# A change to a kernel

A Trainium2 kernel in raw Bass. Each change is traced through the code before it is run; then its result is given, and at the end why.

## The inputs

The reference program's inputs, by name, type and shape:

~~~text
x: float32 [32, 64, 256]
ctx_2048: float32 [32, 64, 256]
L0_xattn_gamma: float32 [64]
L0_xattn_beta: float32 [64]
L0_xattn_Wq: float32 [512, 64]
L0_xattn_bq: float32 [512]
L0_xattn_Wkv: float32 [1024, 64]
L0_xattn_bkv: float32 [1024]
L0_xattn_Wo: float32 [64, 512]
L0_xattn_bo: float32 [64]
L1_xattn_ln1_w: float32 [256]
L1_xattn_ln1_b: float32 [256]
L1_xattn_ln2_w: float32 [256]
L1_xattn_ln2_b: float32 [256]
L1_xattn_maa_x: float32 [256]
L1_xattn_maa_w: float32 [256]
L1_xattn_maa_k: float32 [256]
L1_xattn_maa_v: float32 [256]
L1_xattn_maa_r: float32 [256]
L1_xattn_maa_g: float32 [256]
L1_xattn_maa_w1: float32 [256, 160]
L1_xattn_maa_w2: float32 [5, 32, 256]
L1_xattn_time_decay: float32 [256]
L1_xattn_decay_w1: float32 [256, 64]
L1_xattn_decay_w2: float32 [64, 256]
L1_xattn_faaaa: float32 [32, 8, 1]
L1_xattn_Wr: float32 [256, 256]
L1_xattn_Wk: float32 [256, 256]
L1_xattn_Wv: float32 [256, 256]
L1_xattn_Wg: float32 [256, 256]
L1_xattn_Wo: float32 [256, 256]
L1_xattn_gn_w: float32 [256]
L1_xattn_gn_b: float32 [256]
L1_xattn_fmaa_k: float32 [256]
L1_xattn_fmaa_r: float32 [256]
L1_xattn_fWk: float32 [256, 256]
L1_xattn_fWr: float32 [256, 256]
L1_xattn_fWv: float32 [256, 256]
~~~

## The kernel

This version passes the check below. Parts that the changes do not touch are left out, as marked.

~~~python
import numpy as np
import concourse.bass as bass
from concourse import mybir
from concourse.alu_op_type import AluOpType as ALU
from contextlib import ExitStack
FP32 = mybir.dt.float32
FR = mybir.dt.float32r
ACT = mybir.ActivationFunctionType
B, L, C = 32, 64, 256
P = 128
PAIRS = B // 2
CC = 64
HP = 4
UNITS = 2 * HP
QT = C // P
VW = CC + 1
G = 8
GROUPS = B // G
GT = G * L
TT = GT // P
CT = C // P
HS = 8
MAA = 5
MD = 32
DD = 64
EPS = 1e-5
VECTORS = ["ln1_w", "ln1_b", "ln2_w", "ln2_b", "maa_x", "maa_w", "maa_k", "maa_v", "maa_r", "maa_g",
           "time_decay", "faaaa", "gn_w", "gn_b", "fmaa_k", "fmaa_r"]
SQUARES = ["Wr", "Wk", "Wv", "Wg", "Wo", "fWk", "fWr", "fWv"]
FIELDS0 = [("wqn", HP * P), ("wkn", HP * P), ("wvn", HP * P), ("wqb", HP * P), ("wo", HP * CC), ("bv", HP),
           ("gamma", 1), ("beta", 1), ("bo", 1), ("mean64", P), ("pick", 2 * P), ("ident", P)]
FIELDS = [*[(n, CT) for n in VECTORS],
# ... lines 33 to 35 left out
def offsets(fields):
    at, out = 0, {}
    for name, width in fields:
        out[name] = (at, width)
        at += width
    return out, at
OFF, WIDTH = offsets(FIELDS)
OFF0, WIDTH0 = offsets(FIELDS0)
def build(nc, x, xs, ctxs, params, params0, shift, state, out):
    es = ExitStack()
    with es:
        def sb(name, shape):
            return es.enter_context(nc.sbuf_tensor(name, shape, FP32))
        def sem(name):
            return es.enter_context(nc.semaphore(name))
        params_sb = sb("params_sb", [P, WIDTH])
        def par(name, *dims):
            at, width = OFF[name]
            v = params_sb[:, at:at + width]
            if len(dims) == 2:
                v = v.rearrange("p (a b) -> p a b", a=dims[0])
            return v
        banks = [es.enter_context(nc.psum_tensor(f"bank{b}", [P, 512], FP32)) for b in range(8)]
        X = sb("X", [P, PAIRS, C])
# ... lines 60 to 66 left out
def buffers(build_layer):
    def run(nc, *args):
        with ExitStack() as es:
            build_layer(nc, lambda name, shape, dtype=FP32: es.enter_context(nc.sbuf_tensor(name, shape, dtype)),
                        *args)
    return run
@buffers
def layer0(nc, sb, sem, ident, banks, X, shift_sb, state_sb, eps, params_sb, x, xs, ctxs, params, params0, shift,
           state):
    p0 = sb("params0_sb", [P, WIDTH0])
    def par0(name, *dims):
        at, width = OFF0[name]
        t = p0[:, at:at + width]
        return t.rearrange("p (a b) -> p a b", a=dims[0]) if dims else t
# ... lines 81 to 83 left out
    H = 2 * HP
    SCALE = CC ** -0.5
# ... lines 86 to 101 left out
    x2 = [sb(f"x2_{s}", [P, C], FR) for s in range(2)]
# ... lines 103 to 117 left out
    def heads(bank):
        return bank[:, :].rearrange("p (h n) -> p h n", h=HP)
    def z_half(parity):
        return banks[4 + parity][:, 0:HP * CC].rearrange("p (h c) -> p h c", h=HP)
# ... lines 122 to 161 left out
    ITEMS = {0: [("qq", 0)], 1: [("qq", 1), ("z", 0)], 2: [("qq", 2), ("z", 1)], 3: [("qq", 3)]}
    TURN = {("qq", 0): 0, ("qq", 1): 1, ("z", 0): 2, ("qq", 2): 3, ("z", 1): 4, ("qq", 3): 5}
    def bank_of(item):
        return misc[TURN[item] % 2]
    U = HP
    LAST = U * B
    with nc.Block() as block:
# ... lines 169 to 173 left out
            def load(n, par):
                for half in range(2):
                    rows = slice(CC * half, CC * half + CC)
                    sp.dma_start(xd[par][rows, :], xs[bass.ds(n, 1), :, :]).then_inc(sample_loaded[par], 16)
                    sp.dma_start(cd[par][rows, :], ctxs[bass.ds(n, 1), :, :]).then_inc(sample_loaded[par], 16)
# ... lines 179 to 191 left out
        def _(pool):
            def wait_apart(semaphore, value):
                pool.wait_ge(semaphore, value)
                pool.sem_inc(pool_went, 1)
            def prepare(n, par, loads):
                wait_apart(sample_loaded[par], 64 * loads)
                nc.gpsimd.tensor_scalar(c1[par][:, :], cd[par][:, :], 1.0, 0.0, ALU.mult, ALU.add)\
                    .then_inc(rounded, 1)
                pool.wait_ge(rounded, n + 1)
                nc.gpsimd.tensor_tensor(c2[par][:, :], cd[par][:, :], c1[par][:, :].bitcast(FP32), ALU.subtract)\
                    .then_inc(prepared, 1)
                wait_apart(xn_ready, n + 1)
                nc.gpsimd.tensor_scalar(x1[par][:, :], xn[:, :], 1.0, 0.0, ALU.mult, ALU.add).then_inc(x_hi, 1)
            def normalise(g, u):
                s = u % 2
                wait_apart(recip_ready, g + 1)
                for h in range(2):
                    for q in range(QT):
                        n = 2 * h + q
                        row = probs[:, s, h, q, :]
                        nc.gpsimd.tensor_scalar(row, row, recip[:, s, n:n + 1], 1.0, ALU.mult, ALU.mult)\
                            .then_inc(norm_ready, 1)
# ... lines 214 to 216 left out
            def body(i, last):
                for s in range(2):
                    for v in range(U):
                        g = 2 * U * i + (U * s + v)
                        if not last or U * s + v + 1 < 2 * U:
                            normalise(g + 1, v + 1)
                        if v == 2 and not last:
                            prepare(2 * i + (s + 2), s, i + 2)
# ... lines 225 to 228 left out
        def _(dve):
            def shape3(bank):
                return bank[:, :].rearrange("p (a n) -> p a n", a=2)
# ... lines 232 to 248 left out
            dve.wait_ge(gn_offsets, 1)
            nc.vector.tensor_tensor(spread[:, :], offset[:, :], offset[:, :], ALU.mult).then_inc(gn_offsets, 1)
            dve.wait_ge(gn_offsets, 2)
            nc.vector.tensor_tensor(spread[:, :], spread[:, :], var, ALU.add).then_inc(gn_offsets, 1)
            dve.wait_ge(gn_rstd, 1)
            nc.vector.tensor_scalar(gn_scale[:, :], rstd[:, :], par0("gamma"), None, ALU.mult).then_inc(gn_affine, 1)
            dve.wait_ge(gn_affine, 1)
            nc.vector.tensor_tensor(shift_neg[:, :], gn_scale[:, :], misc[0][:, B:2 * B], ALU.mult)\
# ... lines 257 to 261 left out
            def affine(n, par, loads):
                dve.wait_ge(sample_loaded[par], 64 * loads)
                nc.vector.tensor_scalar(xn[:, :], xd[par][:, :], gn_scale[:, bass.ds(n, 1)],
                                        gn_shift[:, bass.ds(n, 1)], ALU.mult, ALU.add).then_inc(xn_ready, 1)
            def lower_part(n, par):
                dve.wait_ge(x_hi, n + 1)
                nc.vector.tensor_tensor(x2[par][0:CC, :], xn[0:CC, :], x1[par][0:CC, :].bitcast(FP32), ALU.subtract)\
                    .then_inc(x_parts, 1)
                dve.wait_ge(x_parts, n + 1)
# ... lines 271 to 273 left out
            for b in range(2):
# ... lines 275 to 281 left out
                nc.vector.tensor_tensor(wz[CC:P, b::2, :], z_half(b)[CC:P], wz[CC:P, b::2, :].bitcast(FP32),
                                        ALU.subtract).then_inc(split, 1)
            nc.vector.tensor_tensor(out_bias[:, :], par0("bo"), banks[7][:, 0:1], ALU.add).then_inc(split, 1)
            dve.wait_ge(split, 7)
            dve.sem_inc(weights_ready, 1)
            def row_max(g, u):
                s = u % 2
                dve.wait_ge(scores_ready, g + 1)
                for h in range(2):
                    ins = nc.vector.tensor_reduce(neg_max[:, s, 2 * h:2 * h + 2], shape3(scores[s][h]),
                                                  mybir.AxisListType.X, ALU.max, negate=True)
                ins.then_inc(max_ready, 1)
            def invert_sums(g, u):
                s = u % 2
                dve.wait_ge(probs_ready, 4 * g + 4)
                nc.vector.reciprocal(recip[:, s, :], sums[:, s, :]).then_inc(recip_ready, 1)
            def copy_pT(g, h):
                dve.wait_ge(turned_ready, 2 * g + (h + 1))
                nc.vector.tensor_copy(pT[:, h, :, :], shape3(turned)).then_inc(pT_ready, 1)
            def take_lo(n, v):
                dve.wait_ge(qq_hi, U * n + (v + 1))
                bank = bank_of(("qq", v))
                slot = qq[CC:P, v, :, :]
                nc.vector.tensor_tensor(slot, shape3(bank)[CC:P], slot.bitcast(FP32), ALU.subtract)\
                    .then_inc(qq_ready, 1)
# ... lines 307 to 312 left out
            def take_output(m, s):
                dve.wait_ge(acc_ready, m + 1)
                nc.vector.tensor_copy(o[:, :, s * CC:(s + 1) * CC], acc[s]).then_inc(o_ready, 1)
            def add_residual(i):
                dve.wait_ge(out_ready, i + 1)
                xi = X[:, bass.ds(i, 1), :].rearrange("p a n -> p (a n)")
                nc.vector.scalar_tensor_tensor(xi, out_T, out_bias[:, 0:1], xi, ALU.add, ALU.add)\
                    .then_inc(residual_added, 1)
# ... lines 321 to 348 left out
        @block.scalar
        def _(act):
            act.dma_start(p0[:, :], params0).then_inc(loaded_params0, 16)
            act.wait_ge(eps_set, 1)
            act.wait_ge(gn_vars, 1)
            nc.scalar.activation(rstd[:, :], misc[0][:, 2 * B:3 * B], ACT.Ln, bias=eps[:, 0:1]).then_inc(gn_log, 1)
            act.wait_ge(gn_log, 1)
            nc.scalar.activation(rstd[:, :], rstd[:, :], ACT.Exp, scale=-0.5).then_inc(gn_rstd, 1)
            act.wait_ge(folded, 1)
            for b in range(2):
                nc.scalar.activation(w1[:, b::2, :], heads(banks[b]), ACT.Copy, scale=SCALE).then_inc(hi_split, 1)
                nc.scalar.activation(w2[:, b::2, :], heads(banks[2 + b]), ACT.Copy, scale=SCALE).then_inc(hi_split, 1)
                nc.scalar.copy(wz[:, b::2, :], z_half(b)).then_inc(hi_split, 1)
            def exps(g, u):
                s = u % 2
                act.wait_ge(max_ready, g + 1)
                for h in range(2):
                    if h == 1 and not isinstance(g, int) or h == 1 and g >= 2:
                        act.wait_ge(turned_ready, 2 * (g - 1))
                    for q in range(QT):
                        n = 2 * h + q
                        nc.scalar.activation(probs[:, s, h, q, :], scores[s][h][:, q * C:(q + 1) * C], ACT.Exp,
                                             bias=neg_max[:, s, n:n + 1], accum_out=sums[:, s, n:n + 1])\
                            .then_inc(probs_ready, 1)
            def take(n, par, item):
                kind, v = item
                bank = bank_of(item)
                if kind == "qq":
                    act.wait_ge(qq_full, U * n + (v + 1))
                    nc.scalar.copy(qq[:, v, :, :], bank[:, :].rearrange("p (a n) -> p a n", a=2)).then_inc(qq_hi, 1)
                else:
                    act.wait_ge(z_full, QT * n + (v + 1))
                    nc.scalar.copy(z[par][:, v, :], bank[:, :]).then_inc(z_ready, 1)
            for v in range(U):
# ... lines 383 to 401 left out
        def _(pe):
# ... lines 403 to 426 left out
            ins.then_inc(folded, 1)
            def product(n, par, item):
                kind, v = item
                bank = bank_of(item)
                first = isinstance(n, int) and n == 0
                if item == ("qq", 0) and not first:
                    pe.wait_ge(z_ready, QT * (n - 1) + 2)
                if item == ("qq", 1) and not first:
                    pe.wait_ge(qq_ready, U * (n - 1) + 4)
                if item == ("z", 0):
                    pe.wait_ge(qq_ready, U * n + 1)
                if item == ("qq", 2):
                    pe.wait_ge(qq_ready, U * n + 2)
                if item == ("z", 1):
                    pe.wait_ge(z_ready, QT * n + 1)
                if item == ("qq", 3):
                    pe.wait_ge(qq_ready, U * n + 3)
                if v == 0:
                    pe.wait_ge(prepared, n + 1)
                    pe.wait_ge(x_parts, n + 1)
                if kind == "qq":
                    for h in range(2):
                        out = bank[:, h * C:(h + 1) * C]
                        nc.tensor.matmul(out, w1[:, 2 * v + h, :], x1[par][:, :], start=True, stop=False)
                        ins = nc.tensor.matmul(out, w2[:, 2 * v + h, :], x2[par][:, :], start=False, stop=True)
                    ins.then_inc(qq_full, 1)
                else:
                    cols = slice(v * P, (v + 1) * P)
                    nc.tensor.matmul(bank[:, :], c1[par][:, cols], wz[:, :, :], start=True, stop=False)
                    nc.tensor.matmul(bank[:, :], c2[par][:, cols], wz[:, :, :], start=False, stop=True)\
                        .then_inc(z_full, 1)
# ... lines 458 to 468 left out
            def turn(g, v, h):
                pe.wait_ge(norm_ready, 4 * g + (2 * h + 2))
                pe.wait_ge(pT_ready, 2 * g + (h + 1))
                for k in range(QT):
                    for q in range(QT):
                        ins = nc.tensor.transpose(turned[:, k * C + q * P:k * C + q * P + P],
                                                  probs[:, v % 2, h, q, k * P:(k + 1) * P], ident)
                ins.then_inc(turned_ready, 1)
            def attend(g, s, v, h):
                pe.wait_ge(pT_ready, 2 * g + (h + 2))
                for k in range(QT):
                    for q in range(QT):
                        head = 2 * v + h
                        ins = nc.tensor.matmul(acc[s][:, q, :], pT[:, h, k, q * P:(q + 1) * P],
                                               z[s][:, k, head * CC:(head + 1) * CC],
                                               start=head == 0 and k == 0 and q == 0,
                                               stop=head == H - 1 and k == QT - 1, skip_group_check=True)
                return ins
# ... lines 487 to 521 left out
            def turn_out(i):
                pe.wait_ge(o_ready, 2 * i + 2)
                for q in range(QT):
                    ins = nc.tensor.transpose(out_T[:, q * P:(q + 1) * P], o[:, q, :], ident)
                ins.then_inc(out_ready, 1)
# ... lines 527 to 533 left out
def layer1(nc, sb, sem, par, ident, banks, X, shift_sb, state_sb, eps, out):
# ... lines 535 to 538 left out
    W = {n: par(n, CT, C) for n in SQUARES}
    vec = {n: par(n) for n in VECTORS}
    class Norm:
        def __init__(self, name):
# ... lines 543 to 556 left out
            self.diff_done = sem("l1_diff_" + name)
    N1, N2 = Norm("time"), Norm("channel")
    low1 = sb("low1", [P, GT])
    low2 = sb("low2", [MD, GT])
    xj = [sb(f"xj{j}", [P, CT, GT]) for j in range(MAA)]
    xx = xj[MAA - 1]
    dh = sb("dh", [DD, GT])
    we = sb("we", [P, CT, GT])
    wd = sb("wd", [P, CT, G, L])
    r = sb("r", [P, CT, GT])
    k = sb("k", [P, CT, GT])
    v1 = sb("v1", [P, CT, GT])
    vhi = sb("vhi", [P, CT, GT], FR)
    vlo = sb("vlo", [P, CT, GT], FR)
    spread = sb("spread_fr", [P, HS, P], FR)
    g = sb("g", [P, CT, GT])
    qv = sb("qv", [P, CT, GT])
    RING = 3
    VRING = 2
    a = sb("a", [P, RING, G, L])
    s = sb("s", [P, RING, GT])
    rs = sb("rs", [P, RING, GT])
    yc = sb("yc", [P, CT, GT])
    yd = sb("yd", [P, CT, GT])
    sq = sb("sq", [P, CT, GT])
    fx = [sb(f"fx{n}", [P, CT, GT]) for n in range(2)]
    kk = sb("kk", [P, CT, GT])
    rr = sb("rr", [P, CT, GT])
    names = ["go", "const", "xx", "low", "tanh", "mix", "mixt", "xj",
             "proj", "evac", "wdec", "sig", "gate", "vh", "vl", "vb", "a0", "a", "s", "rs", "y", "ruk", "q", "qv", "yc",
             "gm", "yd", "sq", "var", "lnv", "grs", "n1", "n2", "yg", "o", "x2", "fk", "fr", "kk", "kr", "kq", "rr",
             "rg", "f", "fm", "out", "stored"]
    S = {n: sem("l1_" + n) for n in names}
    y_banks = banks[0:2]
    proj_banks = banks[2:6]
    mix_banks = banks[2:4]
    v_banks = banks[4:6]
    c_banks = banks[6:8]
    def grouped(t):
        return t.rearrange("p (b l) -> p b l", b=G)
    def token_tiles(bank):
        return bank.rearrange("p (a n) -> p a n", a=2)
    PROJ = [("dec1", 0), ("k", 0), ("k", 1), ("dec2", 0), ("dec2", 1), ("r", 0), ("r", 1), ("v", 0), ("v", 1),
            ("g", 0), ("g", 1), ("q", 0), ("q", 1)]
    AT = {item: n for n, item in enumerate(PROJ)}
    NP = AT["q", 0]
    NE = AT["g", 0]
    MIX = [(j, c) for j in (0, 1, 3, 2, 4) for c in range(CT)]
    MIX_ORDER = [j for j, c in MIX if c == 1]
    NM = len(MIX)
    SRC = {"dec1": 0, "k": 1, "v": 2, "r": 3, "g": 4}
    MAA_NAMES = ["maa_w", "maa_k", "maa_v", "maa_r", "maa_g"]
    STEPS = [(c, t) for c in range(CT) for t in range(HS)]
    NS = len(STEPS)
    def schedule(engine, between, during):
        between(-2, False, False, True)
        during(-2, False, False, True)
        between(-1, True, False, True)
        during(-1, True, False, True)
# ... lines 616 to 622 left out
    with nc.Block() as block:
        @block.sync
        def _(sp):
            with sp.Fori(0, GROUPS) as i:
                sp.wait_ge(S["out"], 2 * (i + 1))
                sp.dma_start(out[:, bass.ds(i * TT, TT), :], X[:, bass.ds(i * TT, TT), :]).then_inc(S["stored"], 16)
            sp.wait_ge(S["stored"], 16 * GROUPS)
        @block.gpsimd
        def _(pool):
            nc.gpsimd.memset(wd[:, :, :, 0:1], 0.0)
            def state_in(N, i, which):
                for c in range(CT):
                    nc.gpsimd.tensor_copy(N.xa[:, c, :, 0], shift_sb[:, which, c, bass.ds(i * G, G)])\
                        .then_inc(N.state_in, 1)
            def diff(N, i, c):
                pool.wait_ge(N.affine_done, CT * i + c + 1)
                pool.wait_ge(N.state_in, CT * i + c + 1)
                nc.gpsimd.tensor_tensor(grouped(N.sx[:, c, :]), N.xa[:, c, :, 0:L], N.xa[:, c, :, 1:L + 1],
                                        ALU.subtract).then_inc(N.diff_done, 1)
            def first_state(i, n):
                c, t = STEPS[n]
                nc.gpsimd.tensor_copy(a[:, n % RING, :, 0], state_sb[:, c, t, bass.ds(i * G, G)])\
                    .then_inc(S["a0"], 1)
            def weigh(i, n):
                c, t = STEPS[n]
                m = n % RING
                pool.wait_ge(S["s"], NS * i + n + 1)
                if n + RING < NS:
                    first_state(i, n + RING)
                if n >= RING:
                    pool.wait_ge(S["y"], NS * i + (n - RING + 1))
                nc.gpsimd.tensor_tensor(rs[:, m, :], r[:, c, :], s[:, m, :], ALU.mult).then_inc(S["rs"], 1)
            def add_input(i, n):
                j, c = MIX[n]
                pool.wait_ge(S["mixt"], NM * i + n + 1)
                nc.gpsimd.tensor_tensor(grouped(xj[j][:, c, :]), grouped(xj[j][:, c, :]), N1.xa[:, c, :, 1:L + 1],
                                        ALU.add).then_inc(S["xj"], 1)
            def add_output(i, b):
                pool.wait_ge(S["fm"], 2 * i + b + 1)
                xb = X[:, bass.ds(i * TT + 2 * b, 2), :]
                nc.gpsimd.tensor_tensor(xb, token_tiles(rr[:, b, :]), xb, ALU.add).then_inc(S["out"], 1)
            def between(i, project, c, norm):
                pass
            def during(i, recur, chan, mix):
                if recur:
                    for n in range(RING):
                        first_state(i + 1, n)
                if mix:
                    state_in(N1, i + 2, 1)
                if chan:
                    state_in(N2, i, 0)
                if mix:
                    for c in range(CT):
                        diff(N1, i + 2, c)
                for n in range(NS):
                    if recur:
                        weigh(i + 1, n)
                    if chan and n in (3, 4):
                        diff(N2, i, n - 3)
                    if mix and 0 <= n - 7 < NM:
                        add_input(i + 2, n - 7)
                if mix:
                    for n in range(NS - 7, NM):
                        add_input(i + 2, n)
                if chan:
                    for b in range(2):
                        add_output(i, b)
            schedule(pool, between, during)
        @block.vector
        def _(dve):
            nc.vector.tensor_copy(spread[:, :, :], par("spread", HS, P)).then_inc(S["const"], 1)
            def moments(N, i, tile):
                for j in range(TT):
                    nc.vector.bn_stats(N.stat[:, j, :], tile(j)).then_inc(N.stats_done, 1)
                dve.wait_ge(N.stats_done, TT * i + TT)
                dve.sem_inc(S["go"], 1)
                for j in range(TT):
                    nc.vector.bn_aggr(N.mom[:, j, :], N.stat[:, j, :]).then_inc(N.moments_done, 1)
            def normalise(N, i, tile):
                dve.wait_ge(N.rstd_done, i + 1)
                for j in range(TT):
                    nc.vector.tensor_scalar(N.xh[:, j, :], tile(j), N.mom[:, j, 0:1], N.rstd[:, j:j + 1],
                                            ALU.subtract, ALU.mult).then_inc(N.normalised, 1)
            def tiles_of(i):
                return lambda j: X[:, bass.ds(i * TT + j, 1), :].rearrange("p a n -> p (a n)")
            def mixed(dst, N, weight, c, done):
                nc.vector.scalar_tensor_tensor(grouped(dst[:, c, :]), grouped(N.sx[:, c, :]),
                                               vec[weight][:, c:c + 1], N.xa[:, c, :, 1:L + 1],
                                               ALU.mult, ALU.add).then_inc(done, 1)
            def mix_difference(i, n):
                j, c = MIX[n]
                dve.wait_ge(S["mix"], NM * i + n + 1)
                nc.vector.scalar_tensor_tensor(xj[j][:, c, :], mix_banks[n % 2][:, :], vec[MAA_NAMES[j]][:, c:c + 1],
                                               N1.sx[:, c, :], ALU.add, ALU.mult).then_inc(S["mixt"], 1)
            def recur_step(i, n):
                c, t = STEPS[n]
                m = n % RING
                dve.wait_ge(S["vb"], NS * i + n + 1)
                nc.vector.tensor_tensor(a[:, m, :, 1:L], grouped(v_banks[n % VRING][:, :])[:, :, 0:L - 1],
                                        grouped(k[:, c, :])[:, :, 0:L - 1], ALU.mult).then_inc(S["a"], 1)
                dve.wait_ge(S["a"], NS * i + n + 1)
                dve.wait_ge(S["a0"], NS * i + n + 1)
                if n >= RING:
                    dve.wait_ge(S["rs"], NS * i + (n - RING + 1))
                nc.vector.tensor_tensor_scan(s[:, m, :], wd[:, c, :, :].rearrange("p b l -> p (b l)"),
                                             a[:, m, :, :].rearrange("p b l -> p (b l)"), 0.0,
                                             ALU.mult, ALU.add).then_inc(S["s"], 1)
            def between(i, project, chan, norm):
                if chan:
                    for c in range(CT):
                        dve.wait_ge(S["y"], NS * i + (c + 1) * HS)
                        nc.vector.tensor_tensor(yc[:, c, :], y_banks[c][:, :], qv[:, c, :], ALU.add)\
                            .then_inc(S["yc"], 1)
                    for c in range(CT):
                        dve.wait_ge(S["gm"], CT * i + c + 1)
                        nc.vector.tensor_tensor(yd[:, c, :], yc[:, c, :], c_banks[c][:, :], ALU.subtract)\
                            .then_inc(S["yd"], 1)
                if norm:
                    moments(N1, i + 2, tiles_of(i + 2))
                if chan:
                    for c in range(CT):
                        dve.wait_ge(S["grs"], CT * i + c + 1)
                        nc.vector.tensor_tensor(yd[:, c, :], yd[:, c, :], yc[:, c, :], ALU.mult).then_inc(S["n1"], 1)
                    for c in range(CT):
                        dve.wait_ge(S["n1"], CT * i + c + 1)
                        nc.vector.tensor_scalar(yd[:, c, :], yd[:, c, :], vec["gn_w"][:, c:c + 1],
                                                vec["gn_b"][:, c:c + 1], ALU.mult, ALU.add).then_inc(S["n2"], 1)
                    for c in range(CT):
                        dve.wait_ge(S["n2"], CT * i + c + 1)
                        nc.vector.tensor_tensor(yc[:, c, :], yd[:, c, :], g[:, c, :], ALU.mult).then_inc(S["yg"], 1)
                if norm:
                    normalise(N1, i + 2, tiles_of(i + 2))
                if project:
                    for c in range(CT):
                        dve.wait_ge(S["evac"], NE * (i + 1) + (AT["r", c] + 1))
                        nc.vector.scalar_tensor_tensor(qv[:, c, :], k[:, c, :], vec["faaaa"][:, c:c + 1], r[:, c, :],
                                                       ALU.mult, ALU.mult).then_inc(S["ruk"], 1)
                    for c in range(CT):
                        dve.wait_ge(S["vh"], CT * (i + 1) + c + 1)
                        nc.vector.tensor_tensor(vlo[:, c, :], v1[:, c, :], vhi[:, c, :].bitcast(FP32), ALU.subtract)\
                            .then_inc(S["vl"], 1)
                if chan:
                    for b in range(2):
                        dve.wait_ge(S["o"], 2 * i + b + 1)
                        xb = X[:, bass.ds(i * TT + 2 * b, 2), :]
                        nc.vector.tensor_tensor(xb, token_tiles(c_banks[b][:, :]), xb, ALU.add).then_inc(S["x2"], 1)
                    dve.wait_ge(S["x2"], 2 * (i + 1))
                    dve.sem_inc(S["go"], 1)
                    moments(N2, i, tiles_of(i))
                if project:
                    for c in range(CT):
                        dve.wait_ge(S["sig"], CT * (i + 1) + c + 1)
                        nc.vector.tensor_tensor(g[:, c, :], proj_banks[AT["g", c] % 4][:, :], g[:, c, :], ALU.mult)\
                            .then_inc(S["gate"], 1)
                if project:
                    for c in range(CT):
                        dve.wait_ge(S["q"], CT * (i + 1) + c + 1)
                        nc.vector.tensor_tensor(qv[:, c, :], proj_banks[AT["q", c] % 4][:, :], v1[:, c, :], ALU.mult)\
                            .then_inc(S["qv"], 1)
            def during(i, recur, chan, mix):
                if recur:
                    dve.wait_ge(S["wdec"], CT * (i + 2))
                for n in range(NS):
                    if chan and n == 1:
                        normalise(N2, i, tiles_of(i))
                    if mix and n == 2:
                        for c in range(CT):
                            dve.wait_ge(N1.diff_done, CT * (i + 2) + c + 1)
                            mixed(xx, N1, "maa_x", c, S["xx"])
                    if chan and n in (6, 7):
                        for c in range(CT):
                            dve.wait_ge(N2.diff_done, CT * i + c + 1)
                            mixed(fx[n - 6], N2, ("fmaa_k", "fmaa_r")[n - 6], c, S[("fk", "fr")[n - 6]])
                    if recur:
                        recur_step(i + 1, n)
                    if mix and 0 <= n - 6 < NM:
                        mix_difference(i + 2, n - 6)
                if chan:
                    for b in range(2):
                        dve.wait_ge(S["f"], 2 * i + b + 1)
                        dve.wait_ge(S["rg"], 2 * i + b + 1)
                        nc.vector.tensor_tensor(rr[:, b, :], c_banks[b][:, :], rr[:, b, :], ALU.mult)\
                            .then_inc(S["fm"], 1)
            schedule(dve, between, during)
        @block.scalar
        def _(act):
            def log_var(N, i):
                act.wait_ge(N.moments_done, TT * i + TT)
                nc.scalar.activation(N.rstd[:, :], N.mom[:, :, 1], ACT.Ln, bias=eps[:, 0:1]).then_inc(N.log_done, 1)
            def inverse_std(N, i):
                act.wait_ge(N.log_done, i + 1)
                nc.scalar.activation(N.rstd[:, :], N.rstd[:, :], ACT.Exp, scale=-0.5).then_inc(N.rstd_done, 1)
            def affine(N, i, w, b, at):
                for c in range(CT):
                    act.wait_ge(N.turned, CT * i + c + 1)
                    nc.scalar.activation(N.xa[:, c, :, 1:L + 1], grouped(at[c][:, :]), ACT.Identity,
                                         scale=vec[w][:, c:c + 1], bias=vec[b][:, c:c + 1]).then_inc(N.affine_done, 1)
            def take(i, name, c):
                n = AT[name, c]
                act.wait_ge(S["proj"], NP * i + n + 1)
                bank = proj_banks[n % 4]
                if name == "dec1":
                    nc.scalar.activation(dh[:, :], bank[0:DD, :], ACT.Tanh).then_inc(S["evac"], 1)
                elif name == "dec2":
                    nc.scalar.activation(we[:, c, :], bank[:, :], ACT.Exp, bias=vec["time_decay"][:, c:c + 1])\
                        .then_inc(S["evac"], 1)
                    act.wait_ge(S["evac"], NE * i + n + 1)
                    nc.scalar.activation(wd[:, c, :, 1:L], grouped(we[:, c, :])[:, :, 0:L - 1], ACT.Exp, scale=-1.0)\
                        .then_inc(S["wdec"], 1)
                elif name == "g":
                    nc.scalar.activation(g[:, c, :], bank[:, :], ACT.Sigmoid).then_inc(S["sig"], 1)
                else:
                    nc.scalar.copy({"k": k, "r": r, "v": v1}[name][:, c, :], bank[:, :]).then_inc(S["evac"], 1)
                    if name == "v":
                        act.wait_ge(S["evac"], NE * i + n + 1)
                        nc.scalar.copy(vhi[:, c, :], v1[:, c, :]).then_inc(S["vh"], 1)
            def between(i, project, chan, norm):
                if project:
                    take(i + 1, "dec1", 0)
                    if chan:
                        act.wait_ge(S["rs"], NS * (i + 1))
                    take(i + 1, "k", 0)
                    take(i + 1, "k", 1)
                if chan:
                    for c in range(CT):
                        act.wait_ge(S["yd"], CT * i + c + 1)
                        nc.scalar.activation(sq[:, c, :], yd[:, c, :], ACT.Square).then_inc(S["sq"], 1)
                    for c in range(CT):
                        act.wait_ge(S["var"], CT * i + c + 1)
                        nc.scalar.activation(sq[:, c, :], c_banks[c][:, :], ACT.Ln, bias=eps[:, 0:1])\
                            .then_inc(S["lnv"], 1)
                if norm:
                    log_var(N1, i + 2)
                if chan:
                    for c in range(CT):
                        act.wait_ge(S["lnv"], CT * i + c + 1)
                        nc.scalar.activation(yc[:, c, :], sq[:, c, :], ACT.Exp, scale=-0.5).then_inc(S["grs"], 1)
                if norm:
                    inverse_std(N1, i + 2)
                if project:
                    for name in ("dec2", "r", "v"):
                        for c in range(CT):
                            take(i + 1, name, c)
                    if chan:
                        act.wait_ge(S["yg"], CT * (i + 1))
                    for c in range(CT):
                        take(i + 1, "g", c)
                if chan:
                    log_var(N2, i)
                    inverse_std(N2, i)
            def during(i, recur, chan, mix):
                if mix:
                    affine(N1, i + 2, "ln1_w", "ln1_b", mix_banks)
                if chan:
                    affine(N2, i, "ln2_w", "ln2_b", c_banks)
                if mix:
                    act.wait_ge(S["low"], 2 * (i + 2) + 1)
                    nc.scalar.activation(low1[:, :], mix_banks[0][:, :], ACT.Tanh).then_inc(S["tanh"], 1)
                    act.wait_ge(S["low"], 2 * (i + 2) + 2)
                    nc.scalar.activation(low2[:, :], mix_banks[1][0:MD, :], ACT.Tanh).then_inc(S["tanh"], 1)
                if chan:
                    for c in range(CT):
                        act.wait_ge(S["kk"], CT * i + c + 1)
                        nc.scalar.activation(kk[:, c, :], c_banks[c][:, :], ACT.Relu).then_inc(S["kr"], 1)
                    for c in range(CT):
                        act.wait_ge(S["kr"], CT * i + c + 1)
                        nc.scalar.activation(kk[:, c, :], kk[:, c, :], ACT.Square).then_inc(S["kq"], 1)
                    for b in range(2):
                        act.wait_ge(S["rr"], 2 * i + b + 1)
                        nc.scalar.activation(rr[:, b, :], c_banks[b][:, :], ACT.Sigmoid).then_inc(S["rg"], 1)
            schedule(act, between, during)
        @block.tensor
        def _(pe):
            pe.wait_ge(S["const"], 1)
            def turn(N, i, at):
                for c in range(CT):
                    for j in range(TT):
                        if c == 0:
                            pe.wait_ge(N.normalised, TT * i + j + 1)
                        ins = nc.tensor.transpose(at[c][:, j * P:(j + 1) * P], N.xh[:, j, c * P:(c + 1) * P], ident)
                    ins.then_inc(N.turned, 1)
            def product(bank, w, src, co):
                for ci in range(CT):
                    ins = nc.tensor.matmul(bank, w[:, ci, co], src[:, ci, :], start=ci == 0, stop=ci == CT - 1)
                return ins
            def token_product(b, w, src):
                for j in range(2):
                    tok = slice((2 * b + j) * P, (2 * b + j + 1) * P)
                    for ci in range(CT):
                        ins = nc.tensor.matmul(c_banks[b][:, j * C:(j + 1) * C], src[:, ci, tok], w[:, ci, :],
                                               start=ci == 0, stop=ci == CT - 1)
                return ins
            def mix_product(i, n):
                j, c = MIX[n]
                if n < 2:
                    pe.wait_ge(S["tanh"], 2 * i + n + 1)
                else:
                    pe.wait_ge(S["mixt"], NM * i + (n - 1))
                w, src, at = (maa_w2g, low2, 0) if j == 4 else (maa_w2, low1, MD * j)
                nc.tensor.matmul(mix_banks[n % 2][:, :], w[at:at + MD, c * P:(c + 1) * P], src[at:at + MD, :],
                                 start=True, stop=True).then_inc(S["mix"], 1)
            def project_item(i, name, c):
                n = AT[name, c]
                if n >= 4:
                    pe.wait_ge(S["evac"], NE * i + (n - 3))
                elif n < 2:
                    pe.wait_ge(S["mixt"], NM * i + (NM - 1 + n))
                bank = proj_banks[n % 4]
                if name == "dec2":
                    pe.wait_ge(S["evac"], NE * i + 1)
                    ins = nc.tensor.matmul(bank[:, :], decay_w2[0:DD, c * P:(c + 1) * P], dh[:, :],
                                           start=True, stop=True)
                elif name == "q":
                    pe.wait_ge(S["ruk"], CT * i + c + 1)
                    nc.tensor.matmul(bank[:, :], ones8, qv[:, c, :], start=True, stop=True).then_inc(S["q"], 1)
                    return
                else:
                    j = SRC[name]
                    pe.wait_ge(S["xj"], NM * i + CT * (MIX_ORDER.index(j) + 1))
                    if name == "dec1":
                        ins = product(bank[0:DD, :], decay_w1, xj[j], slice(0, DD))
                    else:
                        ins = product(bank[:, :], W["W" + name], xj[j], slice(c * P, (c + 1) * P))
                ins.then_inc(S["proj"], 1)
            def spread_v(i, n):
                c, t = STEPS[n]
                if n >= VRING:
                    pe.wait_ge(S["a"], NS * i + (n - VRING + 1))
                if t == 0:
                    pe.wait_ge(S["vl"], CT * i + c + 1)
                bank = v_banks[n % VRING]
                nc.tensor.matmul(bank[:, :], spread[:, t, :], vhi[:, c, :], start=True, stop=False)
                nc.tensor.matmul(bank[:, :], spread[:, t, :], vlo[:, c, :], start=False, stop=True)\
                    .then_inc(S["vb"], 1)
            def sum_rs(i, n):
                c, t = STEPS[n]
                pe.wait_ge(S["rs"], NS * i + n + 1)
                nc.tensor.matmul(y_banks[c][:, :], gather[:, t, :], rs[:, n % RING, :], start=t == 0,
                                 stop=t == HS - 1).then_inc(S["y"], 1)
            def between(i, project, chan, norm):
                if project:
                    project_item(i + 1, "dec1", 0)
                if chan:
                    for c in range(CT):
                        pe.wait_ge(S["yc"], CT * i + c + 1)
                        nc.tensor.matmul(c_banks[c][:, :], mean8, yc[:, c, :], start=True, stop=True)\
                            .then_inc(S["gm"], 1)
                if project:
                    project_item(i + 1, "k", 0)
                    project_item(i + 1, "k", 1)
                if chan:
                    for c in range(CT):
                        pe.wait_ge(S["sq"], CT * i + c + 1)
                        nc.tensor.matmul(c_banks[c][:, :], mean8, sq[:, c, :], start=True, stop=True)\
                            .then_inc(S["var"], 1)
                if project:
                    for name in ("dec2", "r", "v"):
                        for c in range(CT):
                            project_item(i + 1, name, c)
                if chan:
                    pe.wait_ge(S["yg"], CT * (i + 1))
                    for b in range(2):
                        token_product(b, W["Wo"], yc).then_inc(S["o"], 1)
                if project:
                    for name in ("g", "q"):
                        for c in range(CT):
                            project_item(i + 1, name, c)
            def during(i, recur, chan, mix):
                if recur:
                    pe.wait_ge(S["qv"], CT * (i + 2))
                if mix:
                    turn(N1, i + 2, mix_banks)
                if recur:
                    for n in range(VRING):
                        spread_v(i + 1, n)
                for n in range(NS):
                    if recur and n + VRING < NS:
                        spread_v(i + 1, n + VRING)
                    if chan and n == 2:
                        turn(N2, i, c_banks)
                    if mix and n == 3:
                        pe.wait_ge(S["xx"], CT * (i + 3))
                        product(mix_banks[0][:, :], maa_w1, xx, slice(0, P)).then_inc(S["low"], 1)
                    if mix and n == 4:
                        product(mix_banks[1][0:MD, :], maa_w1, xx, slice(P, P + MD)).then_inc(S["low"], 1)
                    if mix and 0 <= n - 5 < NM:
                        mix_product(i + 2, n - 5)
                    if chan and n in (8, 9):
                        c = n - 8
                        pe.wait_ge(S["fk"], CT * (i + 1))
                        product(c_banks[c][:, :], W["fWk"], fx[0], slice(c * P, (c + 1) * P)).then_inc(S["kk"], 1)
                    if chan and n in (10, 11):
                        b = n - 10
                        pe.wait_ge(S["fr"], CT * (i + 1))
                        pe.wait_ge(S["kr"], CT * i + b + 1)
                        token_product(b, W["fWr"], fx[1]).then_inc(S["rr"], 1)
                    if chan and n in (14, 15):
                        b = n - 14
                        pe.wait_ge(S["kq"], CT * (i + 1))
                        pe.wait_ge(S["rg"], 2 * i + b + 1)
                        token_product(b, W["fWv"], kk).then_inc(S["f"], 1)
                    if recur and n > 0:
                        sum_rs(i + 1, n - 1)
                if recur:
                    sum_rs(i + 1, NS - 1)
            schedule(pe, between, during)
def constants():
    p = np.arange(P)
    head = p[:, None] // HS == p[None, :] // HS
    spread = np.stack([(head & (p[:, None] % HS == t)) for t in range(HS)], 1).astype(np.float32)
    gather = np.stack([(head & (p[None, :] % HS == t)) for t in range(HS)], 1).astype(np.float32)
    head = head.astype(np.float32)
    return {"ones8": head,
            "mean8": head / np.float32(HS), "spread": spread.reshape(P, -1), "gather": gather.reshape(P, -1)}
def constants0():
    p = np.arange(P)
    sample = (p[:, None] // CC == p[None, :] // CC).astype(np.float32)
    pick = np.stack([np.broadcast_to((p // CC == s)[:, None], (P, P)) for s in range(2)], 1).astype(np.float32)
    return {"mean64": sample / np.float32(CC), "pick": pick.reshape(P, -1) / np.float32(CC),
            "ident": np.eye(P, dtype=np.float32)}
def tiles(a):
    return a.reshape(-1, P, a.shape[1]).transpose(1, 0, 2).reshape(P, -1)
def pack0(inputs):
    def l0(name):
        return np.asarray(inputs["L0_xattn_" + name])
    def twice(a):
        return np.concatenate([a, a], 0)
    def doubled(w):
        return tiles(np.concatenate([w, w], 1))
# ... lines 1052 to 1061 left out
    def l1(name):
        return np.asarray(inputs["L1_xattn_" + name])
    def padded(a):
        full = np.zeros((P, a.shape[1]), a.dtype)
        full[:a.shape[0]] = a
        return full
# ... lines 1068 to 1074 left out
def kernel(**inputs):
# ... lines 1076 to 1084 left out
    aps = {n: nc.dram_tensor(n, v.shape, FP32, kind="ExternalInput").ap() for n, v in arrays.items()}
    out = nc.dram_tensor("out_dram", (PAIRS, P, C), FP32, kind="ExternalOutput").ap()
# ... lines 1087 to 1092 left out
~~~

## The check

Each version is built for the chip and then run in the instruction-level simulator with its race detector on. The run must end, and the outputs must be finite and agree with the reference within bounds. A version can fail by a data race, a semaphore race, a deadlock, NaN or inf, wrong values, a read of memory that it has not written, or a refusal by the build. The simulator fills memory that was never written with NaN and refuses most reads of bytes that still belong to an earlier tile.

## Change 1, to the kernel above

~~~diff
--- before.py
+++ after.py
@@ -571,7 +571,7 @@
     spread = sb("spread_fr", [P, HS, P], FR)
     g = sb("g", [P, CT, GT])
     qv = sb("qv", [P, CT, GT])
-    RING = 3
+    RING = 4
     VRING = 2
     a = sb("a", [P, RING, G, L])
     s = sb("s", [P, RING, GT])
@@ -583,24 +583,23 @@
     kk = sb("kk", [P, CT, GT])
     rr = sb("rr", [P, CT, GT])
     names = ["go", "const", "xx", "low", "tanh", "mix", "mixt", "xj",
-             "proj", "evac", "wdec", "sig", "gate", "vh", "vl", "vb", "a0", "a", "s", "rs", "y", "ruk", "q", "qv", "yc",
+             "proj", "evac", "wdec", "gp", "sig", "gate", "vh", "vl", "vb", "a0", "a", "s", "rs", "y", "ruk", "q", "qv", "yc",
              "gm", "yd", "sq", "var", "lnv", "grs", "n1", "n2", "yg", "o", "x2", "fk", "fr", "kk", "kr", "kq", "rr",
              "rg", "f", "fm", "out", "stored"]
     S = {n: sem("l1_" + n) for n in names}
     y_banks = banks[0:2]
     proj_banks = banks[2:6]
     mix_banks = banks[2:4]
-    v_banks = banks[4:6]
+    v_banks = [banks[5], banks[4]]
     c_banks = banks[6:8]
     def grouped(t):
         return t.rearrange("p (b l) -> p b l", b=G)
     def token_tiles(bank):
         return bank.rearrange("p (a n) -> p a n", a=2)
     PROJ = [("dec1", 0), ("k", 0), ("k", 1), ("dec2", 0), ("dec2", 1), ("r", 0), ("r", 1), ("v", 0), ("v", 1),
-            ("g", 0), ("g", 1), ("q", 0), ("q", 1)]
+            ("q", 0), ("q", 1)]
     AT = {item: n for n, item in enumerate(PROJ)}
     NP = AT["q", 0]
-    NE = AT["g", 0]
     MIX = [(j, c) for j in (0, 1, 3, 2, 4) for c in range(CT)]
     MIX_ORDER = [j for j, c in MIX if c == 1]
     NM = len(MIX)
@@ -671,18 +670,17 @@
                     state_in(N1, i + 2, 1)
                 if chan:
                     state_in(N2, i, 0)
-                if mix:
-                    for c in range(CT):
-                        diff(N1, i + 2, c)
                 for n in range(NS):
                     if recur:
                         weigh(i + 1, n)
-                    if chan and n in (3, 4):
-                        diff(N2, i, n - 3)
-                    if mix and 0 <= n - 7 < NM:
-                        add_input(i + 2, n - 7)
+                    if mix and n < CT:
+                        diff(N1, i + 2, n)
+                    if chan and n in (4, 5):
+                        diff(N2, i, n - 4)
+                    if mix and 0 <= n - 8 < NM:
+                        add_input(i + 2, n - 8)
                 if mix:
-                    for n in range(NS - 7, NM):
+                    for n in range(NS - 8, NM):
                         add_input(i + 2, n)
                 if chan:
                     for b in range(2):
@@ -754,7 +752,7 @@
                     normalise(N1, i + 2, tiles_of(i + 2))
                 if project:
                     for c in range(CT):
-                        dve.wait_ge(S["evac"], NE * (i + 1) + (AT["r", c] + 1))
+                        dve.wait_ge(S["evac"], NP * (i + 1) + (AT["r", c] + 1))
                         nc.vector.scalar_tensor_tensor(qv[:, c, :], k[:, c, :], vec["faaaa"][:, c:c + 1], r[:, c, :],
                                                        ALU.mult, ALU.mult).then_inc(S["ruk"], 1)
                     for c in range(CT):
@@ -769,11 +767,6 @@
                     dve.wait_ge(S["x2"], 2 * (i + 1))
                     dve.sem_inc(S["go"], 1)
                     moments(N2, i, tiles_of(i))
-                if project:
-                    for c in range(CT):
-                        dve.wait_ge(S["sig"], CT * (i + 1) + c + 1)
-                        nc.vector.tensor_tensor(g[:, c, :], proj_banks[AT["g", c] % 4][:, :], g[:, c, :], ALU.mult)\
-                            .then_inc(S["gate"], 1)
                 if project:
                     for c in range(CT):
                         dve.wait_ge(S["q"], CT * (i + 1) + c + 1)
@@ -785,18 +778,25 @@
                 for n in range(NS):
                     if chan and n == 1:
                         normalise(N2, i, tiles_of(i))
-                    if mix and n == 2:
+                    if mix and n == 3:
                         for c in range(CT):
                             dve.wait_ge(N1.diff_done, CT * (i + 2) + c + 1)
                             mixed(xx, N1, "maa_x", c, S["xx"])
-                    if chan and n in (6, 7):
+                    if chan and n in (7, 8):
                         for c in range(CT):
                             dve.wait_ge(N2.diff_done, CT * i + c + 1)
-                            mixed(fx[n - 6], N2, ("fmaa_k", "fmaa_r")[n - 6], c, S[("fk", "fr")[n - 6]])
+                            mixed(fx[n - 7], N2, ("fmaa_k", "fmaa_r")[n - 7], c, S[("fk", "fr")[n - 7]])
+                    if recur and n in (1, 2):
+                        c = n - 1
+                        dve.wait_ge(S["sig"], CT * (i + 1) + c + 1)
+                        nc.vector.tensor_tensor(g[:, c, :], c_banks[c][:, :], g[:, c, :], ALU.mult)\
+                            .then_inc(S["gate"], 1)
                     if recur:
                         recur_step(i + 1, n)
-                    if mix and 0 <= n - 6 < NM:
-                        mix_difference(i + 2, n - 6)
+                    if mix and 0 <= n - 7 < NM:
+                        mix_difference(i + 2, n - 7)
+                if mix:
+                    mix_difference(i + 2, NM - 1)
                 if chan:
                     for b in range(2):
                         dve.wait_ge(S["f"], 2 * i + b + 1)
@@ -826,15 +826,13 @@
                 elif name == "dec2":
                     nc.scalar.activation(we[:, c, :], bank[:, :], ACT.Exp, bias=vec["time_decay"][:, c:c + 1])\
                         .then_inc(S["evac"], 1)
-                    act.wait_ge(S["evac"], NE * i + n + 1)
+                    act.wait_ge(S["evac"], NP * i + n + 1)
                     nc.scalar.activation(wd[:, c, :, 1:L], grouped(we[:, c, :])[:, :, 0:L - 1], ACT.Exp, scale=-1.0)\
                         .then_inc(S["wdec"], 1)
-                elif name == "g":
-                    nc.scalar.activation(g[:, c, :], bank[:, :], ACT.Sigmoid).then_inc(S["sig"], 1)
                 else:
                     nc.scalar.copy({"k": k, "r": r, "v": v1}[name][:, c, :], bank[:, :]).then_inc(S["evac"], 1)
                     if name == "v":
-                        act.wait_ge(S["evac"], NE * i + n + 1)
+                        act.wait_ge(S["evac"], NP * i + n + 1)
                         nc.scalar.copy(vhi[:, c, :], v1[:, c, :]).then_inc(S["vh"], 1)
             def between(i, project, chan, norm):
                 if project:
@@ -863,16 +861,18 @@
                     for name in ("dec2", "r", "v"):
                         for c in range(CT):
                             take(i + 1, name, c)
-                    if chan:
-                        act.wait_ge(S["yg"], CT * (i + 1))
-                    for c in range(CT):
-                        take(i + 1, "g", c)
                 if chan:
                     log_var(N2, i)
                     inverse_std(N2, i)
             def during(i, recur, chan, mix):
                 if mix:
                     affine(N1, i + 2, "ln1_w", "ln1_b", mix_banks)
+                if recur:
+                    if chan:
+                        act.wait_ge(S["yg"], CT * (i + 1))
+                    for c in range(CT):
+                        act.wait_ge(S["gp"], CT * (i + 1) + c + 1)
+                        nc.scalar.activation(g[:, c, :], c_banks[c][:, :], ACT.Sigmoid).then_inc(S["sig"], 1)
                 if chan:
                     affine(N2, i, "ln2_w", "ln2_b", c_banks)
                 if mix:
@@ -924,12 +924,12 @@
             def project_item(i, name, c):
                 n = AT[name, c]
                 if n >= 4:
-                    pe.wait_ge(S["evac"], NE * i + (n - 3))
+                    pe.wait_ge(S["evac"], NP * i + (n - 3))
                 elif n < 2:
                     pe.wait_ge(S["mixt"], NM * i + (NM - 1 + n))
                 bank = proj_banks[n % 4]
                 if name == "dec2":
-                    pe.wait_ge(S["evac"], NE * i + 1)
+                    pe.wait_ge(S["evac"], NP * i + 1)
                     ins = nc.tensor.matmul(bank[:, :], decay_w2[0:DD, c * P:(c + 1) * P], dh[:, :],
                                            start=True, stop=True)
                 elif name == "q":
@@ -984,35 +984,41 @@
                     for b in range(2):
                         token_product(b, W["Wo"], yc).then_inc(S["o"], 1)
                 if project:
-                    for name in ("g", "q"):
-                        for c in range(CT):
-                            project_item(i + 1, name, c)
+                    for c in range(CT):
+                        project_item(i + 1, "q", c)
             def during(i, recur, chan, mix):
                 if recur:
+                    spread_v(i + 1, 0)
                     pe.wait_ge(S["qv"], CT * (i + 2))
+                    spread_v(i + 1, 1)
                 if mix:
                     turn(N1, i + 2, mix_banks)
-                if recur:
-                    for n in range(VRING):
-                        spread_v(i + 1, n)
                 for n in range(NS):
                     if recur and n + VRING < NS:
                         spread_v(i + 1, n + VRING)
-                    if chan and n == 2:
+                    if recur and n in (0, 1):
+                        if chan and n == 0:
+                            pe.wait_ge(S["x2"], 2 * (i + 1))
+                        pe.wait_ge(S["xj"], NM * (i + 2))
+                        product(c_banks[n][:, :], W["Wg"], xj[SRC["g"]], slice(n * P, (n + 1) * P))\
+                            .then_inc(S["gp"], 1)
+                    if chan and n == 3:
+                        if recur:
+                            pe.wait_ge(S["gate"], CT * (i + 2))
                         turn(N2, i, c_banks)
-                    if mix and n == 3:
+                    if mix and n == 4:
                         pe.wait_ge(S["xx"], CT * (i + 3))
                         product(mix_banks[0][:, :], maa_w1, xx, slice(0, P)).then_inc(S["low"], 1)
-                    if mix and n == 4:
+                    if mix and n == 5:
                         product(mix_banks[1][0:MD, :], maa_w1, xx, slice(P, P + MD)).then_inc(S["low"], 1)
-                    if mix and 0 <= n - 5 < NM:
-                        mix_product(i + 2, n - 5)
-                    if chan and n in (8, 9):
-                        c = n - 8
+                    if mix and 0 <= n - 6 < NM:
+                        mix_product(i + 2, n - 6)
+                    if chan and n in (9, 10):
+                        c = n - 9
                         pe.wait_ge(S["fk"], CT * (i + 1))
                         product(c_banks[c][:, :], W["fWk"], fx[0], slice(c * P, (c + 1) * P)).then_inc(S["kk"], 1)
-                    if chan and n in (10, 11):
-                        b = n - 10
+                    if chan and n in (11, 12):
+                        b = n - 11
                         pe.wait_ge(S["fr"], CT * (i + 1))
                         pe.wait_ge(S["kr"], CT * i + b + 1)
                         token_product(b, W["fWr"], fx[1]).then_inc(S["rr"], 1)
~~~

### Trace

1. The diff, in order.
 - `RING` 3→4: the buffers `a`, `s`, `rs` and the waits that use RING.
 - New semaphore "gp". `v_banks` becomes banks 5, 4.
 - The `g` items leave `PROJ` and `NE` goes; "evac" now counts by `NP`.
 - Pool: `diff(N1)` moves behind `weigh` 0 and 1, `diff(N2)` to n = 4, 5, `add_input` one step later.
 - DVE: the gate moves from `between` to `during` n = 1, 2 and reads `c_banks`; the mixing steps move one later, with a tail `mix_difference`.
 - ACT: the sigmoid moves into `during`, after `affine(N1)`.
 - PE: the g product moves to `during` n = 0, 1 into `c_banks`; `spread_v` 0 and 1 move around the "qv" wait and `turn(N1)`; later steps shift by one.

2. Counts. `PROJ` is dec1 0, k 1–2, dec2 3–4, r 5–6, v 7–8, q 9–10, so `NP` = 9. "evac" gets dec1 1, k 2, dec2 2, r 2, v 2 = 9 per group, and "proj" also 9. `NM` = 10: `mix_product` n = 6..15 covers 0..9, `mix_difference` n = 7..15 covers 0..8 plus the tail 9, and `add_input` n = 8..15 covers 0..7 plus the tail `range(8, 10)`. All agree.

3. Ring of 4. Does a prologue write hit a live slot? `first_state(i + 1, 0..3)` touches slots last scanned at steps 12..15; Pool passed `pool.wait_ge(S["s"], NS * i + n + 1)` for n = 15 first. At n = 5 the scan waits rs ≥ base+2 (items 0, 1) and slot 1 held item 1. `weigh(5)` waits y ≥ base+2, which frees rs slot 1. At n = 15, `first_state(15)` came in `weigh(11)`. Across groups, DVE waits for all 16 "y" before the next scan. The ring closes.

4. Space. Each of the three buffers gains 512 × 4 = 2 KiB per partition, 6 KiB in all. The printed layer1 buffers come to roughly 118 KiB, plus norms, X and parameters; the full total has unseen parts, and nothing printed puts it near the limit.

5. PSUM banks 2–5. Items map to banks 2 + n%4: v0 is in 5, v1 in 2, q0 in 3, q1 in 4. `spread_v(0)` writes bank 5; `pe.wait_ge(S["vl"], CT * i + c + 1)` follows vh, which follows evac of v0. `spread_v(1)` writes bank 4 after `pe.wait_ge(S["qv"], CT * (i + 2))`, when q1 has been read. `turn(N1)` writes 2 and 3: q0 is read, and DVE passed both "vh" waits before qv, so v1 is evacuated. For the next group, k1 (bank 4) and dec2 (bank 5) follow `sum_rs(15)`, whose rs follows DVE's last v-bank read. No collision here.

6. Banks 6, 7. The g product n = 0 waits x2 ≥ 2(i+1) when `chan`, so DVE has read both Wo products. On i = -1 there is no earlier layer1 use. ACT reads after gp; DVE's gate follows sig; `turn(N2)` waits gate ≥ 2(i+2). In the trip with `chan` but no `recur`, `N.normalised` lies behind x2. The gate takes one PSUM and one SBUF input, which is legal for VectorE, and the bank accesses follow one another.

7. Deadlock? PE n = 0: `spread_v(2)` needs a(1), from DVE step 0, which needs only vb 1 and a0. Then gp 1; ACT finishes affine N1 and issues sig 1; DVE gates, then step 1 gives a(2); PE n = 1 gives `spread_v(3)` and gp 2; DVE step 2 goes on. DVE n = 3 needs both N1 diffs, behind `weigh(1)`, whose s(1) is already issued. PE n = 3 needs both gates, issued. DVE n = 7 needs the N2 diffs behind `weigh(5)`, fed by step 5 and by ACT's affine N2 after PE n = 3. DVE item 0 at n = 7 needs PE n = 6, and PE's `spread_v(8)` there needs step 6. Tail item 9 needs PE n = 15. No cycle.

8. Data in `g` and `xj[4]`. The sigmoid waits `S["yg"]`, so the previous g has been consumed. `xx` is `xj[4]`: DVE rewrites it at n = 3 after both sig waits, hence after both g products read it. Closed.

9. Waits that left with the moved block. The old g item in `between` executed `pe.wait_ge(S["xj"], NM * i + CT * (MIX_ORDER.index(j) + 1))` with j = 4, index 4, so 10. It stood before `turn(N1, i + 2)`. The last one left in `between` is v: j = 2, index 3, so 8 only. Which accesses did the count of 10 protect? `add_input` items 8 and 9 (j = 4, c = 0, 1) read `N1.xa[:, c, :, 1:L + 1]`. ACT's `affine(N1, i + 2)` overwrites exactly those columns; the index has no parity.

10. Is that write still ordered after those reads? First trip: Pool in `during(-2)` runs `add_input(0, 8)` and `(0, 9)`, incrementing xj to 9 and 10. In `between(-1)` PE waits xj ≥ 2, 4, 6, 8 for dec1, k, r, v. In `during(-1)` PE waits vl and qv, then turns N1 group 1; ACT waits only `N.turned` and writes xa. The new wait `pe.wait_ge(S["xj"], NM * (i + 2))` = 10 stands at n = 0, after that turn, and ACT's gp wait follows `affine(N1)`.

11. Could another path carry it? mixt ≥ 10 is DVE's increment, before `add_input(9)`. ACT's `S["rs"]` ≥ NS(i+1) in the steady trips comes from `weigh(15)`, which Pool issues before items 8 and 9. qv, ruk, vl and normalised come from DVE, whose `between` waits on y, gm, grs, n1, n2, evac, vh, o, x2, q and, for the norms, `N.stats_done` and `N.rstd_done`: their chains end at that same rs or at xj ≥ 8. Pool's later increments (a0, state_in, diff_done, out) are consumed only in `during`, after the turn or behind affine itself, or by the store queue; its next rs and xj are waited for only after the turn. So nothing printed orders the reads of items 8 and 9 before the writes, in the prologue and in each middle trip. The Trainium skill's overview says that engines run independently and only semaphores order them. `schedule` is partly left out; its printed calls show no barrier.

12. Weighing. Ring, banks, counts and progress close. The unprotected pair is Pool's read of `N1.xa` in `add_input(…, 8/9)` against ACT's `affine(N1)` of the next group: the wait that ordered them moved behind the turn. In time the reads probably finish well before the write, so values would likely survive, yet a detector that follows semaphores should report it, first at group 0 against group 1. The forecast is a data race; the remaining doubt is how strictly the detector credits order.

Verdict before the run: it fails with a data race (chance of passing: 25 in 100).

### Result

The version failed with a data race.

~~~text
RaceCondition: Single-core race (core 0)
WRITE(xa_time) without proper synchronization with prior op READ(xa_time) which is Pool instruction #627, but this WRITE is only synchronized with Pool instructions through #626.
Prior Instruction I-2354 :  PL TensorTensor wait:S[l1_mixt]>=9 out=[dt.float32@xj4_set:[[1024, 128], [1, 512]]] in=[dt.float32@xj4_set:[[1024, 128], [1, 512]], dt.float32@xa_time_set+1:[[1040, 128], [65, 8], [1, 64]]] op=AluOpType.add  update:S[l1_xj]++1
Current Instruction I-3670 : ACT Activation wait:S[l1_turned_time]>=3 out=[dt.float32@xa_time_set+1:[[1040, 128], [65, 8], [1, 64]]] in=[dt.float32@bank2_set:[[512, 128], [1, 512]], dt.float32@params_sb_set+2:[[7648, 128], [1, 1]], dt.float32@params_sb_set:[[7648, 128], [1, 1]], 0] func=ActivationFunctionType.Identity  update:S[l1_affine_time]++1
~~~

## Trying a fix

Steps 9 to 11 found this. Pool #627, waiting `l1_mixt`>=9, is `add_input(0, 8)`; the ACT write at `l1_turned_time`>=3 is `affine(N1, 1)`, c = 0. Synchronization through #626 matches item 7 and xj>=8. The count of 10 must precede `turn(N1, i + 2)`.

~~~diff
--- before.py
+++ after.py
@@ -991,4 +991,5 @@
                     spread_v(i + 1, 0)
                     pe.wait_ge(S["qv"], CT * (i + 2))
+                    pe.wait_ge(S["xj"], NM * (i + 2))
                     spread_v(i + 1, 1)
                 if mix:
@@ -1000,5 +1001,4 @@
                         if chan and n == 0:
                             pe.wait_ge(S["x2"], 2 * (i + 1))
-                        pe.wait_ge(S["xj"], NM * (i + 2))
                         product(c_banks[n][:, :], W["Wg"], xj[SRC["g"]], slice(n * P, (n + 1) * P))\
                             .then_inc(S["gp"], 1)
~~~

PE now passes xj>=10 per group before the turn whose `N.turned` admits `affine(N1)`, so items 8 and 9 are both ordered, and the later g products stay covered. Pool issues those additions in the previous `during`, needing only mixt, so no cycle appears. The remaining risk is a second race among the moved steps that the first one hid; recounting the rings, banks and `g` shows none. Chance of passing: 87 in 100.

The patched version passed the check.

The pass confirms that a count of 10 ahead of `turn(N1, i + 2)` orders Pool's reads before ACT's overwrite, and that no other fault shows; the patched version was not run on a chip. It cures the fault. The added wait also holds `spread_v(i + 1, 1)` and the turn, which do not touch `N1.xa`. So "must precede" in the try is too strict: a wait of ACT for the same count before `affine(N1, ...)` would order the pair too, without holding those two, as long as the g products keep their own wait.

## Why change 1 failed

The message's rule decides the case: a write must be synchronized with the prior read, whatever the likely timing. Before the change, PE's g item in `between` carried the wait for 2·(4 + 1) = 10 per group, and ACT's wait for the later turn passed that order on to the overwrite. On a chip too nothing orders the pair: the Trainium skill's overview calls unsynced access to one memory by parallel engines a real hazard. No run on a chip shows whether the overwrite can land before the read.

The trace in hindsight. The forecast was right. Steps 9 and 10 decided it: the count of 10 stood before the turn, 8 remains, and the pair is group 0's items 8 and 9 against group 1's affine. The message names item 8; item 9 is not shown.

Step 1's "later steps shift by one" is too wide: the `fWv` products stay at n = 14 and 15. Step 11 has one false phrase: a0 "consumed only in `during`, after the turn". In `during`, DVE needs only `vb` 1 from PE before step 0 waits a0, and `spread_v(i + 1, 0)` is issued before the turn. It changes nothing: step 0's `a` increment comes before its a0 wait, and the first later DVE increment that PE waits for, step 1's `a`, is taken at `spread_v(3)`, after the turn.

The doubt over how strictly the detector credits order is settled: it reports the pair. That `schedule` is partly left out did not matter for the reported pair, which lies in its printed calls. For the middle trips the order of the calls is not printed, and there the patch rests on its pass.

To carry over. When an instruction is moved later together with its semaphore wait, list every buffer that the old wait protected, on other engines too, and check that some path still orders each pair of accesses. Here a PE wait for `xj` also kept ACT from overwriting `xa` while Pool still read it.
